# A change to a kernel

A Trainium2 kernel in raw Bass. Each change is traced through the code before it is run; then its result is given, and at the end why.

## The inputs

From the reference program:

~~~python
kernel_name = 'mk_adaln_ffn_d1_seqx_r4_26e5df'
_drawn_inputs = setup_inputs
def setup_inputs(seed: int=0):
    np.random.seed(seed)
    _w = jnp.asarray
    def _rec_inputs():
        import jax
        import jax.numpy as jnp
        _rk = jax.random.key(seed)
        x = -7.109e-05 + 0.9999 * jax.random.normal(jax.random.fold_in(_rk, 1), (128, 64, 1024), jnp.float32)
        _lenS = 64 - jax.random.randint(jax.random.fold_in(_rk, 7), (128,), 0, max(1, 64 // 4) + 1, jnp.int32)
        _lenS2 = 64 - jax.random.randint(jax.random.fold_in(_rk, 8), (128,), 0, max(1, 64 // 4) + 1, jnp.int32)
        itok_B_0_15 = jax.random.randint(jax.random.fold_in(_rk, 11), (128,), 0, 16, jnp.int32)
        return (x, itok_B_0_15)
    x, itok_B_0_15 = _rec_inputs()
    def _L0_cond_setup():
        import jax, jax.numpy as jnp
        import numpy as np
        B, C, T = (64, 64, 1024)
        S, D = (16, 64)
        key = jax.random.key(seed)
        k1, k2, k3 = jax.random.split(key, 3)
        x = jax.random.normal(k1, (B, C, T), dtype=jnp.float32)
        condition = jax.random.randint(k2, (B,), 0, S, dtype=jnp.int64)
        bound = float(np.sqrt(6.0 / C))
        weights = jax.random.uniform(k3, (S, C, D), dtype=jnp.float32, minval=-bound, maxval=bound)
        return {'x': x, 'condition': condition, 'weights': weights}
    _L0_cond_all = _L0_cond_setup()
    _L0_cond_in = {k: v for k, v in _L0_cond_all.items() if k in ('weights',)}
    del _L0_cond_all
    def _L0_ffn_setup():
        import jax, jax.numpy as jnp
        import numpy as np
        BATCH, TOK, DIM, OUT = (4, 512, 1024, 1024)
        E, R, TOP_K = (8, 16, 2)
        SCALING = 16.0 / R
        key = jax.random.key(seed)
        ks = jax.random.split(key, 6)
        return {'x': jax.random.normal(ks[0], (BATCH, TOK, DIM), dtype=jnp.float32), 'W_base': jax.random.normal(ks[1], (OUT, DIM), dtype=jnp.float32) / np.sqrt(DIM), 'b_base': jax.random.normal(ks[2], (OUT,), dtype=jnp.float32) * 0.01, 'W_gate': jax.random.normal(ks[3], (E, DIM), dtype=jnp.float32) * 0.01, 'A': jax.random.normal(ks[4], (E, R, DIM), dtype=jnp.float32) / np.sqrt(DIM), 'B': jax.random.normal(ks[5], (OUT, OUT // OUT * R * 0 + R), dtype=jnp.float32)[None].repeat(E, 0) * 0.0 + jax.random.normal(ks[5], (E, OUT, R), dtype=jnp.float32) * 0.02}
    _L0_ffn_all = _L0_ffn_setup()
    _L0_ffn_in = {k: v for k, v in _L0_ffn_all.items() if k in ('W_base', 'b_base', 'W_gate', 'A', 'B')}
    del _L0_ffn_all
    return {'x': x, 'itok_B_0_15': itok_B_0_15, 'L0_cond_weights': _L0_cond_in['weights'], 'L0_ffn_W_base': _L0_ffn_in['W_base'], 'L0_ffn_b_base': _L0_ffn_in['b_base'], 'L0_ffn_W_gate': _L0_ffn_in['W_gate'], 'L0_ffn_A': _L0_ffn_in['A'], 'L0_ffn_B': _L0_ffn_in['B']}
def setup_inputs(seed=0):
    import zlib
    import numpy as np
    out = dict(_drawn_inputs(seed))
    spreads = {}
    factors = {'L0_ffn_b_base': 8.0}
    for name, (base, spread) in spreads.items():
        noise = np.random.default_rng([zlib.crc32(name.encode()), seed]).standard_normal(out[name].shape)
        drawn = base * np.exp(spread * noise) if base else spread * noise
        out[name] = jnp.asarray(drawn.astype(out[name].dtype))
    for name, factor in factors.items():
        out[name] = (out[name] * factor).astype(out[name].dtype)
    return out
~~~

## The kernel

This version passes the check below.

~~~python
from contextlib import ExitStack
import concourse.bass as bass
from concourse import mybir
F32 = mybir.dt.float32
F32R = mybir.dt.float32r
I32 = mybir.dt.int32
U32 = mybir.dt.uint32
BF16 = mybir.dt.bfloat16
ALU = mybir.AluOpType
ACT = mybir.ActivationFunctionType
P = 128
BANK = 512
BASE_COLS = [226, 218, 290, 290]
X, Y = 0, 1
B11, B21, B22, NT4, T1, T2, T3 = range(7)
A11, A12, A21, A22 = range(4)
WARM_UP = 12
def adaln_ffn(nc, x, x_t, cond, cond_w, w_t, b_t, b_base, out):
    ROWS, T = x.shape
    C, S, D = cond_w.shape
    ER, O = b_t.shape
    COLS = w_t.shape[1]
    HG = COLS - O
    E = HG - ER
    RANK = ER // E
    TILES = ROWS // P
    KT = T // P
    KH = KT // 2
    PAIRS = TILES // 2
    NB = COLS // 4
    base_at = [sum(BASE_COLS[:c]) for c in range(4)]
    H0_AT = BASE_COLS[0]
    EH = ER // 2
    base_in = [0, EH + E, 0, 0]
    assert C == D == P // 2 and ER == P and E == 8 and sum(BASE_COLS) == O and H0_AT + EH == EH + E + BASE_COLS[1] == NB
    with ExitStack() as ctx:
        def sb(name, shape, dt=F32):
            return ctx.enter_context(nc.sbuf_tensor(name, shape, dt))
        def shared(name, other, shape):
            with nc.sbuf_tensor(name, shape, F32) as whole:
                pass
            return whole, sb(other, shape, F32R)
        def psum(name):
            return ctx.enter_context(nc.psum_tensor(name, [P, BANK], F32))
        def sem(name):
            return ctx.enter_context(nc.semaphore(name))
        cond_sb = sb("cond_sb", [1, cond.shape[1]], I32)
        table = sb("table", [P, S, 2, D], F32R)
        w_hi = sb("w_hi", [P, 2, 7, KH, NB], F32R)
        w_sum, w_lo = shared("w_sum", "w_lo", [P, 2, 7, KH, NB])
        b_hi = sb("b_hi", [P, O], F32R)
        b_raw, b_lo = shared("b_raw", "b_lo", [P, O])
        bias = sb("bias", [P, COLS])
        ident = sb("ident", [P, P])
        expert = sb("expert", [P, E])
        with nc.sbuf_tensor("table_raw", [P, S, D], F32) as table_raw:
            pass
        o_a = sb("o_sb0", [P, O])
        with nc.sbuf_tensor("a_hi2", [P, KH, P], F32R) as a21_hi, nc.sbuf_tensor("a_lo2", [P, KH, P], F32R) as a21_lo:
            pass
        o_sb = [o_a, sb("o_sb1", [P, O])]
        with nc.sbuf_tensor("zeros", [P, BANK], BF16) as zeros:
            pass
        hw, hwt_hi = shared("hw", "hwt_hi", [P, P])
        hwt_lo = sb("hwt_lo", [P, P], F32R)
        raw = [sb(f"raw{j}", [P, KH, P]) for j in range(4)]
        a_hi = [a21_hi if j == A21 else sb(f"a_hi{j}", [P, KH, P], F32R) for j in range(4)]
        a_lo = [a21_lo if j == A21 else sb(f"a_lo{j}", [P, KH, P], F32R) for j in range(4)]
        s_hi = [sb(f"s_hi{j}", [P, KH, P], F32R) for j in range(3)]
        s_sum, s_lo = zip(*[shared(f"s_sum{j}", f"s_lo{j}", [P, KH, P]) for j in range(3)])
        mix = [sb(f"mix{t}", [P, 2, P], F32R) for t in range(2)]
        z_hi_a = sb("z_hi0", [P, 2, NB], F32R)
        z_hi_b = sb("z_hi1", [P, 4, NB], F32R)
        z_sum, z_lo = zip(*[shared(f"z_sum{t}", f"z_lo{t}", [P, 4, NB]) for t in range(2)])
        top = sb("top", [P, 8])
        top_at = sb("top_at", [P, 8], U32)
        one = sb("one", [P, 2])
        e = sb("e", [P, 1])
        den = sb("den", [P, 1])
        e_inv = sb("e_inv", [P, 1])
        eq0 = sb("eq0", [P, E])
        ps_a = [psum(f"ps_a{s}") for s in range(2)]
        ps_b = [psum(f"ps_b{s}") for s in range(2)]
        ps_bank = [psum(f"ps_out{c}") for c in range(4)]
        ps_hwt = ps_bank[3][:, 0:P]
        ps_expert, ps_eq1, ps_route = (ps_bank[3][:, P + j * E:P + (j + 1) * E] for j in range(3))
        OUT3 = P + 4 * E
        ps_out = [ps_bank[c][:, 0:NB] for c in range(3)] + [ps_bank[3][:, OUT3:OUT3 + NB]]
        S2_AT, S3_AT, S1_AT = 0, 1, 2
        s2_hi, s2_lo, s2 = s_hi[S2_AT], s_lo[S2_AT], s_sum[S2_AT]
        s3_hi, s3_lo, s3 = s_hi[S3_AT], s_lo[S3_AT], s_sum[S3_AT]
        s1_hi, s1_lo, s1 = s_hi[S1_AT], s_lo[S1_AT], s_sum[S1_AT]
        last_hw, last_hwt_hi, last_hwt_lo = s3[:, 0, :], s3_hi[:, 0, :], s3_hi[:, 1, :]
        GROUPS = ("B11", "B21", "B12", "B22")
        SIDES = ("left", "right")
        s_cond_in = sem("cond_in")
        s_table_in = sem("table_in")
        s_b_in = sem("b_in")
        s_bias_in = sem("bias_in")
        s_w_in = {(g, s): [sem(f"{g}{s}_in{h}") for h in range(2)] for g in GROUPS for s in (X, Y)}
        s_one = sem("one_made")
        s_zeros = sem("zeros_made")
        s_warm = sem("exp_warm")
        s_mix_clear = sem("mix_clear")
        s_ident = sem("ident_made")
        s_iota = sem("iota_made")
        s_table_hi = sem("table_hi_made")
        s_table_lo = sem("table_lo_made")
        s_b_hi = sem("b_hi_made")
        s_b_lo = sem("b_lo_made")
        s_w0_hi = {g: sem(f"{g}_hi_made") for g in GROUPS}
        s_w0_lo = {g: sem(f"{g}_lo_made") for g in GROUPS}
        s_t_sum = {t: sem(f"T{t}_summed") for t in (1, 2, 3, 4)}
        s_t_hi = {t: sem(f"T{t}_hi_made") for t in (1, 2, 3, 4)}
        s_t_lo = {t: sem(f"T{t}_lo_made") for t in (1, 2, 3, 4)}
        s_first = [[sem(f"first_z{t}_{side}") for side in SIDES] for t in range(2)]
        s_b12_used = [sem(f"B12{s}_used") for s in range(2)]
        s_a11_used = sem("pair0_A11_used")
        s_raw_in = [sem(f"raw{j}_in") for j in range(4)]
        s_a_hi = [sem(f"a{j}_hi_ready") for j in range(4)]
        s_a_lo = [sem(f"a{j}_lo_ready") for j in range(4)]
        s_s_sum = {j: sem(f"S{j}_summed") for j in (1, 2, 3, 4)}
        s_s_hi = {j: sem(f"S{j}_hi_ready") for j in (1, 2, 3, 4)}
        s_s_lo = {j: sem(f"S{j}_lo_ready") for j in (1, 2, 3, 4)}
        s_p = {j: sem(f"P{j}_summed") for j in (1, 2, 3, 4, 5, 6, 7)}
        s_p1_out = sem("P1_copied")
        s_u2 = sem("P1_P6_added")
        s_u3 = sem("P1_P6_P7_added")
        s_z_sum = [[sem(f"z{t}_{side}_added") for side in SIDES] for t in range(2)]
        s_z_hi = [[sem(f"z{t}_{side}_hi_ready") for side in SIDES] for t in range(2)]
        s_z_lo = [[sem(f"z{t}_{side}_lo_ready") for side in SIDES] for t in range(2)]
        s_x_in = [sem(f"x_in{t}") for t in range(2)]
        s_seed = [sem(f"out_{side}_seeded") for side in SIDES]
        s_seed_last = sem("last_b_seeded")
        s_x_bias = [sem(f"x{t}_block3_bias_added") for t in range(2)]
        s_bias_clear = sem("bias_clear")
        s_opened = sem("out_banks_opened")
        s_mix_half = [sem(f"mix{t}_half_ready") for t in range(2)]
        s_mix = [sem(f"mix{t}_ready") for t in range(2)]
        s_mixed = [[sem(f"mixed{t}_{side}") for side in SIDES] for t in range(2)]
        s_h = sem("h_copied")
        s_top = sem("top_ready")
        s_top_at = sem("top_at_ready")
        s_expert = sem("expert_in_psum")
        s_eq = sem("eq_ready")
        s_e = sem("exp_ready")
        s_den = sem("den_ready")
        s_e_inv = sem("e_inv_ready")
        s_route = sem("route_ready")
        s_hw = sem("hw_ready")
        s_hwt = sem("hwt_ready")
        s_hwt_hi = sem("hwt_hi_ready")
        s_hwt_lo = sem("hwt_lo_ready")
        s_out_mm = [[sem(f"out{t}_{side}_summed") for side in SIDES] for t in range(2)]
        s_out = [[sem(f"out{t}_{side}_ready") for side in SIDES] for t in range(2)]
        s_stored = [sem(f"stored{t}") for t in range(2)]
        def base(c):
            return slice(base_at[c], base_at[c] + BASE_COLS[c])
        def blocks(p, c):
            return 2 * p + c % 2 + 1
        def upto(p, s):
            return 2 * p - 1 + s
        def base_of(tile, c):
            return tile[:, base_in[c]:base_in[c] + BASE_COLS[c]]
        def block_of(c):
            return slice(c * NB, (c + 1) * NB)
        def ks(h):
            return slice(2 * h, 2 * h + 2)
        def as_f32(tile):
            return tile.bitcast(F32)
        def z_hi(t, c):
            return z_hi_b[:, c] if t else z_hi_a[:, c % 2]
        def pairs(engine, first, step):
            first()
            with engine.Fori(2, PAIRS - 1) as p:
                step(p, False)
            step(PAIRS - 1, True)
        home = {"B11": T1, "B21": NT4, "B12": T3, "B22": T2}
        block = ctx.enter_context(nc.Block())
        @block.sync
        def _(sp):
            w_src = w_t.rearrange("(k p) n -> p k n", p=P)
            def load_w(g, s):
                half, c = {"B11": (0, s), "B21": (1, s), "B12": (0, 2 + s), "B22": (1, 2 + s)}[g]
                for h in range(2):
                    sp.dma_start(w_sum[:, s, home[g], ks(h), :],
                                 w_src[:, half * KH + 2 * h:half * KH + 2 * h + 2, block_of(c)])\
                        .then_inc(s_w_in[g, s][h], 16)
            def load_raw(p, j):
                tile, half = 2 * p + j // 2, j % 2
                src = x_t[tile] if isinstance(tile, int) else \
                    x_t[bass.ds(tile, 1)].rearrange("a p k r -> (a p) k r")
                sp.dma_start(raw[j][:], src[:, half * KH:(half + 1) * KH, :]).then_inc(s_raw_in[j], 16)
            def load_x(p, t):
                sp.dma_start(o_sb[t][:], x[bass.ds((2 * p + t) * P, P), :]).then_inc(s_x_in[t], 16)
            def store(p, t):
                sp.wait_ge(s_out[t][1], blocks(p, 3))
                sp.dma_start(out[bass.ds((2 * p + t) * P, P), :], o_sb[t][:]).then_inc(s_stored[t], 16)
            load_raw(0, A11)
            load_w("B11", X)
            load_raw(0, A21)
            load_w("B11", Y)
            load_raw(0, A12)
            load_w("B21", X)
            load_raw(0, A22)
            load_w("B21", Y)
            load_w("B12", X)
            for b in range(2):
                sp.dma_start(table_raw[b * C:(b + 1) * C], cond_w).then_inc(s_table_in, 16)
            load_w("B12", Y)
            for c in range(4):
                sp.dma_start(base_of(bias[:, block_of(c)], c),
                             b_base[:, base(c)].to_broadcast([P, BASE_COLS[c]])).then_inc(s_bias_in, 16)
            load_w("B22", X)
            sp.wait_ge(s_a_lo[A11], 1)
            load_raw(1, A11)
            sp.wait_ge(s_a_lo[A21], 1)
            load_raw(1, A21)
            load_w("B22", Y)
            sp.wait_ge(s_a_lo[A22], 1)
            load_raw(1, A22)
            sp.dma_start(b_raw[:], b_t).then_inc(s_b_in, 16)
            sp.wait_ge(s_a_lo[A12], 1)
            load_raw(1, A12)
            sp.wait_ge(s_table_lo, 1)
            load_x(0, 0)
            sp.wait_ge(s_b12_used[Y], 1)
            load_x(0, 1)
            def step(p, last, first=False):
                if first:
                    sp.wait_ge(s_a_lo[A11], 2)
                elif not last:
                    sp.wait_ge(s_s_sum[2], p)
                if not last:
                    load_raw(p + 1, A11)
                    load_raw(p + 1, A21)
                store(p - 1, 0)
                if not last:
                    sp.wait_ge(s_a_lo[A22], p + 1)
                    load_raw(p + 1, A22)
                sp.wait_ge(s_stored[0], 16 * p)
                load_x(p, 0)
                if not last:
                    sp.wait_ge(s_s_lo[4], p)
                    load_raw(p + 1, A12)
                store(p - 1, 1)
                sp.wait_ge(s_stored[1], 16 * p)
                load_x(p, 1)
            pairs(sp, lambda: step(1, False, True), step)
            for t, c in ((0, 0), (0, 1), (0, 2), (1, 0), (1, 1), (1, 2), (1, 3), (0, 3)):
                sp.wait_ge(s_out[t][c // 2], blocks(PAIRS - 1, c))
                sp.dma_start(out[(TILES - 2 + t) * P:(TILES - 1 + t) * P, base(c)], o_sb[t][:, base(c)])\
                    .then_inc(s_stored[t], 16)
            sp.wait_ge(s_stored[0], 16 * (PAIRS + 3))
            sp.wait_ge(s_stored[1], 16 * (PAIRS + 3))
        @block.gpsimd
        def _(pool):
            for t in range(2):
                pool.memset(as_f32(mix[t][:]), 0.0).then_inc(s_mix_clear, 1)
            pool.memset(ident[:], 0.0).then_inc(s_mix_clear, 1)
            pool.iota(expert[:], [[1, E]], base=0, channel_multiplier=0,
                      allow_small_or_imprecise_dtypes=True).then_inc(s_iota, 1)
            pool.wait_ge(s_mix_clear, 3)
            pool.affine_select(out=ident[:], in_=ident[:], compare_op=ALU.not_equal, fill=1.0, base=0,
                               pattern=[[-1, P]], channel_multiplier=1).then_inc(s_ident, 1)
            def a_rest(p, j):
                pool.wait_ge(s_a_hi[j], p + 1)
                pool.tensor_tensor(a_lo[j][:], raw[j][:], as_f32(a_hi[j][:]), ALU.subtract).then_inc(s_a_lo[j], 1)
            def s_rest(p, j, whole, hi, lo):
                pool.wait_ge(s_s_hi[j], p)
                pool.tensor_tensor(lo[:], whole, as_f32(hi[:]), ALU.subtract).then_inc(s_s_lo[j], 1)
            def sum_s1(p, early=False):
                pool.wait_ge(s_raw_in[A21], 16 * p + 16)
                pool.wait_ge(s_raw_in[A22], 16 * p + 16)
                if not early:
                    pool.wait_ge(s_p[5], upto(p - 1, Y))
                pool.tensor_tensor(s1[:], raw[A21][:], raw[A22][:], ALU.add).then_inc(s_s_sum[1], 1)
            def sum_s2(p, early=False):
                pool.wait_ge(s_s_sum[1], p)
                if not early:
                    pool.wait_ge(s_p[3], upto(p - 1, Y))
                pool.tensor_tensor(s2[:], s1[:], raw[A11][:],
                                   ALU.subtract).then_inc(s_s_sum[2], 1)
            def sum_s3(p, early=False):
                pool.wait_ge(s_raw_in[A11], 16 * p + 16)
                pool.wait_ge(s_raw_in[A21], 16 * p + 16)
                if not early:
                    pool.wait_ge(s_p[7], upto(p - 1, Y))
                pool.tensor_tensor(s3[:], raw[A11][:], raw[A21][:], ALU.subtract).then_inc(s_s_sum[3], 1)
            def sum_s4(p):
                pool.wait_ge(s_s_sum[2], p)
                pool.wait_ge(s_a_lo[A12], p + 1)
                pool.tensor_tensor(raw[A12][:], raw[A12][:], s2[:], ALU.subtract).then_inc(s_s_sum[4], 1)
            def fetch_mix(p, t):
                for b in range(2):
                    c = pool.value_load(cond_sb[0:1, bass.ds(p * 4 + t * 2 + b, 1)], min_val=0, max_val=S - 1)
                    part = slice(b * C, (b + 1) * C)
                    if b == 1:
                        pool.wait_ge(s_mix_half[t], p + 1)
                    pool.tensor_copy(mix[t][part, :, b * D:(b + 1) * D],
                                     table[part, bass.ds(c, 1), :, :].rearrange("p a h d -> p (a h) d"))\
                        .then_inc((s_mix_half, s_mix)[b][t], 1)
                pool.wait_ge(s_mix[t], p + 1)
            def x_bias(p, t):
                pool.wait_ge(s_x_in[t], 16 * p + 16)
                pool.tensor_tensor(o_sb[t][:, base(3)], o_sb[t][:, base(3)], bias[:, block_of(3)],
                                   ALU.add).then_inc(s_x_bias[t], 1)
            for j in (A11, A21, A12, A22):
                a_rest(0, j)
            sum_s3(1, True)
            s_rest(1, 3, s3[:], s3_hi, s3_lo)
            pool.wait_ge(s_cond_in, 16)
            pool.wait_ge(s_table_lo, 1)
            for t in range(2):
                fetch_mix(0, t)
            sum_s1(1, True)
            sum_s2(1, True)
            a_rest(1, A11)
            s_rest(1, 1, s1[:], s1_hi, s1_lo)
            a_rest(1, A12)
            sum_s4(1)
            s_rest(1, 2, s2[:], s2_hi, s2_lo)
            pool.wait_ge(s_bias_in, 64)
            x_bias(0, 0)
            x_bias(0, 1)
            def step(p, last):
                a_rest(p, A22)
                pool.wait_ge(s_mixed[0][1], blocks(p - 1, 3))
                fetch_mix(p, 0)
                if not last:
                    a_rest(p + 1, A11)
                pool.wait_ge(s_mixed[1][1], blocks(p - 1, 3))
                fetch_mix(p, 1)
                s_rest(p, 4, raw[A12][:], s2_hi, s2_lo)
                x_bias(p, 0)
                if last:
                    x_bias(p, 1)
                    return
                a_rest(p + 1, A12)
                sum_s3(p + 1)
                sum_s1(p + 1)
                s_rest(p + 1, 3, s3[:], s3_hi, s3_lo)
                sum_s2(p + 1)
                sum_s4(p + 1)
                s_rest(p + 1, 2, s2[:], s2_hi, s2_lo)
                s_rest(p + 1, 1, s1[:], s1_hi, s1_lo)
                x_bias(p, 1)
            pairs(pool, lambda: step(1, False), step)
        @block.scalar
        def _(act):
            act.dma_start(cond_sb[:], cond).then_inc(s_cond_in, 16)
            act.wait_ge(s_one, 1)
            act.activation(e[:], one[:, 0:1], ACT.Exp).then_inc(s_warm, 1)
            def a_top(p, j):
                act.wait_ge(s_raw_in[j], 16 * p + 16)
                act.copy(a_hi[j][:], raw[j][:]).then_inc(s_a_hi[j], 1)
            def sum_top(p, j, whole, hi):
                act.wait_ge(s_s_sum[j], p)
                act.copy(hi[:], whole).then_inc(s_s_hi[j], 1)
            def w_top(g, s, h):
                to = {"B11": B11, "B21": B21, "B12": T3, "B22": B22}[g]
                act.wait_ge(s_w_in[g, s][h], 16)
                act.copy(w_hi[:, s, to, ks(h), :], w_sum[:, s, home[g], ks(h), :]).then_inc(s_w0_hi[g], 1)
            def t_top(t, s, at_g):
                act.wait_ge(s_t_sum[t], s + 1)
                act.copy(w_hi[:, s, at_g], w_sum[:, s, at_g]).then_inc(s_t_hi[t], 1)
            def z_top(t, c, whole):
                act.copy(z_hi(t, c), whole).then_inc(s_z_hi[t][c // 2], 1)
            def first_top(t, c):
                act.wait_ge(s_first[t][c // 2], blocks(0, c))
                z_top(t, c, (ps_a, ps_b)[t][c % 2][:, 0:NB])
            def left_top(p, s):
                act.wait_ge(s_p[2], upto(p, s))
                z_top(0, s, ps_a[s][:, 0:NB])
            def added_top(p, t, c):
                act.wait_ge(s_z_sum[t][c // 2], upto(p, c % 2))
                z_top(t, c, z_sum[t][:, c])
            def p1_copy(p, s):
                act.wait_ge(s_p[1], upto(p, s))
                act.copy(z_sum[1][:, s], ps_a[s][:, 0:NB]).then_inc(s_p1_out, 1)
            def seed(p, t, c, first=False):
                if not first:
                    act.wait_ge(s_out[1 - t][c // 2], blocks(p + t - 1, c))
                act.copy(ps_out[c], bias[:, block_of(c)]).then_inc(s_seed[c // 2], 1)
            def exps(i):
                act.wait_ge(s_top, i + 1)
                act.activation(e[:], top[:, 0:1], ACT.Exp, bias=top[:, 1:2], scale=-1.0).then_inc(s_e, 1)
            def hwt_top(i):
                act.wait_ge(s_hwt, i + 1)
                to = last_hwt_hi if isinstance(i, int) and i == TILES - 1 else hwt_hi
                act.copy(to[:], ps_hwt).then_inc(s_hwt_hi, 1)
            a_top(0, A11)
            w_top("B11", X, 0)
            w_top("B11", X, 1)
            a_top(0, A21)
            w_top("B11", Y, 0)
            w_top("B11", Y, 1)
            a_top(0, A12)
            w_top("B21", X, 0)
            w_top("B21", X, 1)
            a_top(0, A22)
            w_top("B21", Y, 0)
            w_top("B21", Y, 1)
            first_top(0, 0)
            w_top("B12", X, 0)
            w_top("B12", X, 1)
            act.wait_ge(s_table_in, 32)
            act.copy(table[:, :, 0, :], table_raw[:]).then_inc(s_table_hi, 1)
            first_top(1, 0)
            w_top("B12", Y, 0)
            w_top("B12", Y, 1)
            first_top(0, 1)
            act.wait_ge(s_bias_clear, 1)
            act.wait_ge(s_opened, WARM_UP)
            act.wait_ge(s_bias_in, 64)
            for c in range(3):
                seed(0, 0, c, True)
            first_top(1, 1)
            w_top("B22", X, 0)
            w_top("B22", X, 1)
            sum_top(1, 3, s3[:], s3_hi)
            t_top(1, X, T1)
            w_top("B22", Y, 0)
            w_top("B22", Y, 1)
            exps(0)
            t_top(1, Y, T1)
            act.wait_ge(s_a11_used, 1)
            a_top(1, A11)
            act.wait_ge(s_b_in, 16)
            act.copy(b_hi[:], b_raw[:]).then_inc(s_b_hi, 1)
            sum_top(1, 1, s1[:], s1_hi)
            hwt_top(0)
            act.wait_ge(s_b12_used[X], 1)
            t_top(3, X, T3)
            act.wait_ge(s_b12_used[Y], 1)
            first_top(0, 2)
            t_top(2, X, T2)
            first_top(0, 3)
            a_top(1, A12)
            t_top(2, Y, T2)
            seed(0, 1, 0)
            seed(0, 1, 1)
            first_top(1, 2)
            sum_top(1, 2, s2[:], s2_hi)
            t_top(3, Y, T3)
            first_top(1, 3)
            exps(1)
            def step(p, last, first=False):
                a_top(p, A22)
                seed(p - 1, 1, 2)
                p1_copy(p, X)
                if first:
                    t_top(4, X, NT4)
                p1_copy(p, Y)
                if not last:
                    a_top(p + 1, A11)
                hwt_top(2 * p - 1)
                act.wait_ge(s_p[6], upto(p, Y))
                sum_top(p, 4, raw[A12][:], s2_hi)
                left_top(p, X)
                seed(p, 0, 0)
                seed(p, 0, 1)
                if first:
                    t_top(4, Y, NT4)
                left_top(p, Y)
                seed(p, 0, 2)
                if not last:
                    a_top(p + 1, A12)
                exps(2 * p)
                if not last:
                    sum_top(p + 1, 3, s3[:], s3_hi)
                    added_top(p, 1, 2)
                    hwt_top(2 * p)
                    sum_top(p + 1, 1, s1[:], s1_hi)
                    added_top(p, 1, 3)
                    added_top(p, 0, 2)
                    seed(p, 1, 0)
                    seed(p, 1, 1)
                    added_top(p, 0, 3)
                    sum_top(p + 1, 2, s2[:], s2_hi)
                    added_top(p, 1, 0)
                    added_top(p, 1, 1)
                    exps(2 * p + 1)
                else:
                    added_top(p, 1, 0)
                    hwt_top(2 * p)
                    added_top(p, 1, 1)
                    act.copy(ps_b[X][:, 0:NB], bias[:, block_of(2)]).then_inc(s_seed_last, 1)
                    added_top(p, 1, 2)
                    seed(p, 1, 0)
                    seed(p, 1, 1)
                    added_top(p, 1, 3)
                    exps(2 * p + 1)
                    added_top(p, 0, 2)
                    hwt_top(TILES - 1)
                    added_top(p, 0, 3)
            pairs(act, lambda: step(1, False, True), step)
        @block.vector
        def _(dve):
            dve.memset(zeros[:], 0.0).then_inc(s_zeros, 1)
            dve.memset(one[:], 1.0).then_inc(s_one, 1)
            dve.memset(bias[:, H0_AT:NB + base_in[1]], 0.0).then_inc(s_bias_clear, 1)
            def w_rest(g, s, h):
                hi, lo = {"B11": (w_hi[:, s, B11], w_lo[:, s, B11]), "B21": (w_hi[:, s, B21], w_lo[:, s, B21]),
                          "B12": (w_hi[:, s, T3], w_hi[:, s, T2]), "B22": (w_hi[:, s, B22], w_lo[:, s, B22])}[g]
                dve.wait_ge(s_w0_hi[g], 2 * s + h + 1)
                dve.tensor_tensor(lo[:, ks(h), :], w_sum[:, s, home[g], ks(h), :], as_f32(hi[:, ks(h), :]),
                                  ALU.subtract).then_inc(s_w0_lo[g], 1)
            def t_sum(t, s, to, one_at, other_at):
                dve.tensor_tensor(w_sum[:, s, to], w_sum[:, s, one_at], w_sum[:, s, other_at],
                                  ALU.subtract).then_inc(s_t_sum[t], 1)
            def t_rest(t, s, at_g):
                dve.wait_ge(s_t_hi[t], s + 1)
                dve.tensor_tensor(w_lo[:, s, at_g], w_sum[:, s, at_g], as_f32(w_hi[:, s, at_g]),
                                  ALU.subtract).then_inc(s_t_lo[t], 1)
            def z_rest(p, t, c, whole):
                dve.wait_ge(s_z_hi[t][c // 2], blocks(p, c))
                dve.tensor_tensor(z_lo[t][:, c], whole, as_f32(z_hi(t, c)), ALU.subtract).then_inc(s_z_lo[t][c // 2], 1)
            def first_rest(t, c):
                z_rest(0, t, c, (ps_a, ps_b)[t][c % 2][:, 0:NB])
            def left_rest(p, s):
                z_rest(p, 0, s, ps_a[s][:, 0:NB])
            def added_rest(p, t, c):
                z_rest(p, t, c, z_sum[t][:, c])
            def add(bank, other, to):
                return dve.tensor_tensor(to, bank[:, 0:NB], other, ALU.add)
            p1 = [z_sum[1][:, s] for s in range(2)]
            u2 = [z_sum[0][:, 2 + s] for s in range(2)]
            u3 = [z_sum[1][:, 2 + s] for s in range(2)]
            def add_u2(p, s):
                dve.wait_ge(s_p1_out, upto(p, s))
                dve.wait_ge(s_p[6], upto(p, s))
                add(ps_b[s], p1[s], u2[s]).then_inc(s_u2, 1)
            def add_u3(p, s):
                dve.wait_ge(s_p[7], upto(p, s))
                add(ps_b[s], p1[s], u3[s]).then_inc(s_u3, 1)
            def add_b_right(p, s):
                dve.wait_ge(s_p[5], upto(p, s))
                dve.wait_ge(s_u3, upto(p, s))
                add(ps_a[s], u3[s], u3[s]).then_inc(s_z_sum[1][1], 1)
            def add_a_right(p, s):
                dve.wait_ge(s_p[3], upto(p, s))
                dve.wait_ge(s_u2, upto(p, s))
                add(ps_a[s], u2[s], u2[s]).then_inc(s_z_sum[0][1], 1)
            def add_b_left(p, s):
                dve.wait_ge(s_p[4], upto(p, s))
                add(ps_b[s], p1[s], p1[s]).then_inc(s_z_sum[1][0], 1)
            def hwt_rest(i):
                dve.wait_ge(s_hwt_hi, i + 1)
                last = isinstance(i, int) and i == TILES - 1
                hi, lo = (last_hwt_hi, last_hwt_lo) if last else (hwt_hi, hwt_lo)
                dve.tensor_tensor(lo[:], ps_hwt, as_f32(hi[:]), ALU.subtract).then_inc(s_hwt_lo, 1)
            def output(p, t, c, bank=None):
                src = base_of(ps_out[c] if bank is None else bank, c)
                if c == 3:
                    dve.wait_ge(s_x_bias[t], p + 1)
                else:
                    dve.wait_ge(s_x_in[t], 16 * p + 16)
                dve.wait_ge(s_out_mm[t][c // 2], blocks(p, c))
                dve.tensor_tensor(o_sb[t][:, base(c)], src, o_sb[t][:, base(c)], ALU.add).then_inc(s_out[t][c // 2], 1)
            def rank_experts(p, t, to=None):
                i = 2 * p + t
                h_at = hw[:] if to is None else to
                logits = ps_out[1][:, EH:EH + E]
                dve.wait_ge(s_mixed[t][0], blocks(p, 1))
                dve.tensor_copy(h_at[:, EH:], ps_out[1][:, 0:EH]).then_inc(s_h, 1)
                dve.max(top[:], logits).then_inc(s_top, 1)
                dve.wait_ge(s_top, i + 1)
                dve.tensor_copy(h_at[:, 0:EH], ps_out[0][:, H0_AT:NB]).then_inc(s_h, 1)
                dve.max_index(top_at[:], top[:], logits).then_inc(s_top_at, 1)
                dve.wait_ge(s_top_at, i + 1)
                for eq, j in ((eq0[:], 0), (ps_eq1, 1)):
                    dve.tensor_tensor(eq, ps_expert, top_at[:, j:j + 1].to_broadcast([P, E]),
                                      ALU.is_equal).then_inc(s_eq, 1)
            def weigh_experts(p, t, to=None):
                i = 2 * p + t
                h_at = hw[:] if to is None else to
                dve.wait_ge(s_e, i + 1)
                dve.tensor_scalar(den[:], e[:], 1.0, None, ALU.add).then_inc(s_den, 1)
                dve.wait_ge(s_eq, 2 * i + 2)
                dve.scalar_tensor_tensor(ps_route, ps_eq1, e[:], eq0[:],
                                         ALU.mult, ALU.add).then_inc(s_route, 1)
                dve.wait_ge(s_den, i + 1)
                dve.reciprocal(e_inv[:], den[:]).then_inc(s_e_inv, 1)
                dve.wait_ge(s_h, 2 * i + 2)
                dve.wait_ge(s_route, i + 1)
                dve.wait_ge(s_e_inv, i + 1)
                dve.scalar_tensor_tensor(h_at.rearrange("p (e r) -> p e r", e=E),
                                         h_at.rearrange("p (e r) -> p e r", e=E), e_inv[:],
                                         ps_route.unsqueeze(2).to_broadcast([P, E, RANK]),
                                         ALU.mult, ALU.mult).then_inc(s_hw, 1)
            for g, s in (("B11", X), ("B11", Y), ("B21", X), ("B21", Y)):
                for h in range(2):
                    w_rest(g, s, h)
            first_rest(0, 0)
            w_rest("B12", X, 0)
            w_rest("B12", X, 1)
            first_rest(1, 0)
            dve.wait_ge(s_table_hi, 1)
            dve.tensor_tensor(table[:, :, 1, :], table_raw[:], as_f32(table[:, :, 0, :]),
                              ALU.subtract).then_inc(s_table_lo, 1)
            w_rest("B12", Y, 0)
            w_rest("B12", Y, 1)
            first_rest(0, 1)
            first_rest(1, 1)
            dve.wait_ge(s_iota, 1)
            dve.tensor_copy(ps_expert, expert[:]).then_inc(s_expert, 1)
            for s in range(2):
                dve.wait_ge(s_w0_lo["B11"], 2 * s + 2)
                dve.wait_ge(s_w0_lo["B12"], 2 * s + 2)
                t_sum(1, s, T1, T3, T1)
            def other_sums(s):
                dve.wait_ge(s_w0_lo["B22"], 2 * s + 2)
                t_sum(3, s, T3, T2, T3)
                dve.wait_ge(s_t_sum[1], s + 1)
                dve.wait_ge(s_t_sum[3], s + 1)
                t_sum(2, s, T2, T2, T1)
                dve.wait_ge(s_t_sum[2], s + 1)
                t_sum(4, s, NT4, NT4, T2)
            w_rest("B22", X, 0)
            w_rest("B22", X, 1)
            other_sums(X)
            dve.wait_ge(s_expert, 1)
            rank_experts(0, 0)
            w_rest("B22", Y, 0)
            w_rest("B22", Y, 1)
            weigh_experts(0, 0)
            other_sums(Y)
            dve.wait_ge(s_b_hi, 1)
            dve.tensor_tensor(b_lo[:], b_raw[:], as_f32(b_hi[:]), ALU.subtract).then_inc(s_b_lo, 1)
            hwt_rest(0)
            first_rest(0, 2)
            output(0, 0, 0)
            output(0, 0, 1)
            first_rest(0, 3)
            dve.wait_ge(s_t_sum[4], 1)
            t_rest(2, X, T2)
            first_rest(1, 2)
            output(0, 0, 2)
            dve.wait_ge(s_t_sum[4], 2)
            t_rest(2, Y, T2)
            first_rest(1, 3)
            output(0, 0, 3)
            rank_experts(0, 1)
            t_rest(3, X, T3)
            weigh_experts(0, 1)
            def step(p, last, first=False):
                hwt_rest(2 * p - 1)
                if first:
                    t_rest(3, Y, T3)
                add_u2(p, X)
                output(p - 1, 1, 0)
                add_u2(p, Y)
                output(p - 1, 1, 1)
                left_rest(p, X)
                output(p - 1, 1, 2)
                output(p - 1, 1, 3)
                left_rest(p, Y)
                if first:
                    t_rest(1, X, T1)
                add_u3(p, X)
                rank_experts(p, 0)
                add_u3(p, Y)
                weigh_experts(p, 0)
                if first:
                    t_rest(1, Y, T1)
                    t_rest(4, X, NT4)
                    t_rest(4, Y, NT4)
                if not last:
                    add_b_right(p, X)
                    added_rest(p, 1, 2)
                    hwt_rest(2 * p)
                    add_b_right(p, Y)
                    added_rest(p, 1, 3)
                    add_a_right(p, X)
                    output(p, 0, 0)
                    added_rest(p, 0, 2)
                    output(p, 0, 1)
                    add_a_right(p, Y)
                    added_rest(p, 0, 3)
                    add_b_left(p, X)
                    added_rest(p, 1, 0)
                    output(p, 0, 2)
                    add_b_left(p, Y)
                    output(p, 0, 3)
                    added_rest(p, 1, 1)
                    rank_experts(p, 1)
                    weigh_experts(p, 1)
                else:
                    add_b_left(p, X)
                    added_rest(p, 1, 0)
                    hwt_rest(2 * p)
                    add_b_left(p, Y)
                    added_rest(p, 1, 1)
                    add_b_right(p, X)
                    output(p, 0, 0)
                    output(p, 0, 1)
                    added_rest(p, 1, 2)
                    add_b_right(p, Y)
                    added_rest(p, 1, 3)
                    rank_experts(p, 1, last_hw)
                    add_a_right(p, X)
                    weigh_experts(p, 1, last_hw)
                    added_rest(p, 0, 2)
                    add_a_right(p, Y)
                    hwt_rest(TILES - 1)
                    added_rest(p, 0, 3)
                    output(p, 0, 2)
                    output(p, 1, 0)
                    output(p, 1, 1)
                    output(p, 1, 2, ps_b[X])
                    output(p, 1, 3, ps_b[Y])
                    output(p, 0, 3)
            pairs(dve, lambda: step(1, False, True), step)
        @block.tensor
        def _(pe):
            def product(bank, hi, lo, s, g, opens, halfway=None):
                u_hi, u_lo = w_hi[:, s, g], w_lo[:, s, g]
                for k in range(KH):
                    if k == KH // 2 and halfway:
                        halfway()
                    for q, (a, w) in enumerate(((hi, u_hi), (hi, u_lo), (lo, u_hi))):
                        mm = pe.matmul(bank[s][:, 0:NB], a[:, k, :], w[:, k, :],
                                       start=(opens and k == 0 and q == 0),
                                       stop=(k == KH - 1 and q == 2), skip_group_check=not opens)
                return mm
            def mix_block(p, t, c, bank=None):
                pe.wait_ge(s_z_lo[t][c // 2], blocks(p, c))
                pe.wait_ge(s_mix[t], p + 1)
                if c == 3:
                    pe.wait_ge(s_hwt_lo, 2 * p + t + 1)
                elif c == 2:
                    pe.wait_ge(s_seed[1] if bank is None else s_seed_last, 2 * p + t + 1 if bank is None else 1)
                else:
                    pe.wait_ge(s_seed[0], blocks(2 * p + t, c))
                for q, (m, z) in enumerate(((0, z_hi(t, c)), (0, z_lo[t][:, c]), (1, z_hi(t, c)))):
                    mm = pe.matmul(ps_out[c] if bank is None else bank[:, 0:NB], mix[t][:, m, :], z,
                                   start=(c == 3 and q == 0), stop=(q == 2), skip_group_check=True)
                mm.then_inc(s_mixed[t][c // 2], 1)
            def turn_hw(i):
                pe.wait_ge(s_hw, i + 1)
                source = last_hw if isinstance(i, int) and i == TILES - 1 else hw[:]
                pe.transpose(ps_hwt, source, ident[:]).then_inc(s_hwt, 1)
            def lora(t, c, bank=None, last=False):
                h_hi, h_lo = (last_hwt_hi, last_hwt_lo) if last else (hwt_hi, hwt_lo)
                to = base_of(ps_out[c] if bank is None else bank, c)
                for q, (h, b) in enumerate(((h_hi, b_hi), (h_hi, b_lo), (h_lo, b_hi))):
                    mm = pe.matmul(to, h[:], b[:, base(c)], start=False, stop=(q == 2), skip_group_check=True)
                mm.then_inc(s_out_mm[t][c // 2], 1)
            pe.wait_ge(s_zeros, 1)
            for j in range(WARM_UP):
                pe.matmul(ps_bank[j % 4][:], zeros[:, 0:P], zeros[:], start=True, stop=True).then_inc(s_opened, 1)
            def first_product(t, half, g, s, halfway=None):
                u_hi, u_lo = {"B11": (w_hi[:, s, B11], w_lo[:, s, B11]), "B21": (w_hi[:, s, B21], w_lo[:, s, B21]),
                              "B12": (w_hi[:, s, T3], w_hi[:, s, T2]), "B22": (w_hi[:, s, B22], w_lo[:, s, B22])}[g]
                a, bank = 2 * t + half, (ps_a, ps_b)[t][s]
                pe.wait_ge(s_a_lo[a], 1)
                for k in range(KH):
                    if k == KH // 2 and halfway:
                        halfway()
                    if k % 2 == 0:
                        pe.wait_ge(s_w0_lo[g], 2 * s + k // 2 + 1)
                    for q, (u, v) in enumerate(((a_hi, u_hi), (a_hi, u_lo), (a_lo, u_hi))):
                        mm = pe.matmul(bank[:, 0:NB], u[a][:, k, :], v[:, k, :],
                                       start=(half == 0 and k == 0 and q == 0),
                                       stop=(half == 1 and k == KH - 1 and q == 2))
                return mm
            for s in range(2):
                for t in range(2):
                    first_product(t, 0, "B11", s)
            for s in range(2):
                for t in range(2):
                    first_product(t, 1, "B21", s).then_inc(s_first[t][0], 1)
            pe.wait_ge(s_z_lo[0][0], blocks(0, 0))
            first_product(0, 0, "B12", X)
            pe.wait_ge(s_z_lo[1][0], blocks(0, 0))
            first_product(1, 0, "B12", X).then_inc(s_b12_used[X], 1)
            mix_block(0, 0, 0)
            pe.wait_ge(s_z_lo[0][0], blocks(0, 1))
            first_product(0, 0, "B12", Y).then_inc(s_a11_used, 1)
            mix_block(0, 0, 1)
            pe.wait_ge(s_z_lo[1][0], blocks(0, 1))
            first_product(1, 0, "B12", Y).then_inc(s_b12_used[Y], 1)
            first_product(0, 1, "B22", X).then_inc(s_first[0][1], 1)
            pe.wait_ge(s_ident, 1)
            turn_hw(0)
            first_product(0, 1, "B22", Y).then_inc(s_first[0][1], 1)
            pe.wait_ge(s_b_lo, 1)
            pe.wait_ge(s_hwt_lo, 1)
            lora(0, 0)
            lora(0, 1)
            first_product(1, 1, "B22", X).then_inc(s_first[1][1], 1)
            mix_block(0, 0, 2)
            lora(0, 2)
            first_product(1, 1, "B22", Y).then_inc(s_first[1][1], 1)
            mix_block(0, 0, 3)
            lora(0, 3)
            mix_block(0, 1, 0)
            def step(p, last, first=False):
                pe.wait_ge(s_a_lo[A11], p + 1)
                product(ps_a, a_hi[A11], a_lo[A11], X, B11, True, lambda: mix_block(p - 1, 1, 1)).then_inc(s_p[1], 1)
                product(ps_a, a_hi[A11], a_lo[A11], Y, B11, True).then_inc(s_p[1], 1)
                mix_block(p - 1, 1, 2)
                if first:
                    pe.wait_ge(s_t_lo[2], 1)
                pe.wait_ge(s_s_lo[2], p)
                product(ps_b, s2_hi, s2_lo, X, T2, True).then_inc(s_p[6], 1)
                turn_hw(2 * p - 1)
                if first:
                    pe.wait_ge(s_t_lo[2], 2)
                product(ps_b, s2_hi, s2_lo, Y, T2, True).then_inc(s_p[6], 1)
                mix_block(p - 1, 1, 3)
                pe.wait_ge(s_hwt_lo, 2 * p)
                lora(1, 0)
                lora(1, 1)
                pe.wait_ge(s_p1_out, upto(p, X))
                pe.wait_ge(s_a_lo[A12], p + 1)
                product(ps_a, a_hi[A12], a_lo[A12], X, B21, False).then_inc(s_p[2], 1)
                lora(1, 2)
                lora(1, 3)
                pe.wait_ge(s_p1_out, upto(p, Y))
                product(ps_a, a_hi[A12], a_lo[A12], Y, B21, False).then_inc(s_p[2], 1)
                if first:
                    pe.wait_ge(s_t_lo[3], 1)
                pe.wait_ge(s_s_lo[3], p)
                pe.wait_ge(s_u2, upto(p, X))
                product(ps_b, s3_hi, s3_lo, X, T3, False).then_inc(s_p[7], 1)
                mix_block(p, 0, 0)
                if first:
                    pe.wait_ge(s_t_lo[3], 2)
                pe.wait_ge(s_u2, upto(p, Y))
                product(ps_b, s3_hi, s3_lo, Y, T3, False, lambda: mix_block(p, 0, 1)).then_inc(s_p[7], 1)
                def p4(s, halfway=None):
                    if first:
                        pe.wait_ge(s_t_lo[4], s + 1)
                    pe.wait_ge(s_u3, upto(p, s))
                    product(ps_b, a_hi[A22], a_lo[A22], s, NT4, False, halfway).then_inc(s_p[4], 1)
                def p5(s, halfway=None):
                    if first:
                        pe.wait_ge(s_t_lo[1], s + 1)
                    product(ps_a, s1_hi, s1_lo, s, T1, True, halfway).then_inc(s_p[5], 1)
                def p3(s):
                    pe.wait_ge(s_z_sum[1][1], upto(p, s))
                    product(ps_a, s2_hi, s2_lo, s, B22, False).then_inc(s_p[3], 1)
                if not last:
                    pe.wait_ge(s_s_lo[1], p)
                    p5(X)
                    p5(Y, lambda: turn_hw(2 * p))
                    pe.wait_ge(s_s_lo[4], p)
                    p3(X)
                    pe.wait_ge(s_hwt_lo, 2 * p + 1)
                    lora(0, 0)
                    lora(0, 1)
                    p3(Y)
                    pe.wait_ge(s_a_lo[A22], p + 1)
                    p4(X)
                    mix_block(p, 0, 2)
                    lora(0, 2)
                    p4(Y)
                    mix_block(p, 0, 3)
                    lora(0, 3)
                    mix_block(p, 1, 0)
                else:
                    pe.wait_ge(s_a_lo[A22], p + 1)
                    p4(X)
                    p4(Y, lambda: turn_hw(2 * p))
                    pe.wait_ge(s_s_lo[1], p)
                    p5(X)
                    pe.wait_ge(s_hwt_lo, 2 * p + 1)
                    lora(0, 0)
                    lora(0, 1)
                    p5(Y)
                    mix_block(p, 1, 0)
                    mix_block(p, 1, 1)
                    pe.wait_ge(s_s_lo[4], p)
                    p3(X)
                    mix_block(p, 1, 2, ps_b[X])
                    p3(Y)
                    turn_hw(TILES - 1)
                    mix_block(p, 1, 3, ps_b[Y])
                    mix_block(p, 0, 2)
            pairs(pe, lambda: step(1, False, True), step)
            lora(0, 2)
            pe.wait_ge(s_hwt_lo, TILES)
            lora(1, 0, last=True)
            lora(1, 1, last=True)
            lora(1, 2, ps_b[X], True)
            mix_block(PAIRS - 1, 0, 3)
            lora(0, 3)
            lora(1, 3, ps_b[Y], True)
def kernel(x, itok_B_0_15, L0_cond_weights, L0_ffn_W_base, L0_ffn_b_base, L0_ffn_W_gate, L0_ffn_A, L0_ffn_B):
    import numpy as np
    import concourse.bacc as bacc
    from concourse.bass_utils import run_bass_kernel_spmd
    batches, channels, t = x.shape
    experts, rank, _ = L0_ffn_A.shape
    o = L0_ffn_W_base.shape[0]
    rows = np.reshape(x, (batches * channels, t))
    n0 = BASE_COLS[0]
    w_rows = [L0_ffn_W_base[:n0], np.reshape(L0_ffn_A, (experts * rank, t)), L0_ffn_W_gate, L0_ffn_W_base[n0:]]
    arrays = {
        "x": rows,
        "x_t": np.transpose(np.reshape(rows, (-1, P, t // P, P)), (0, 3, 2, 1)),
        "cond": np.reshape(itok_B_0_15, (1, batches)),
        "cond_w": np.transpose(L0_cond_weights, (1, 0, 2)),
        "w_t": np.transpose(np.concatenate(w_rows)),
        "b_t": np.reshape(np.transpose(L0_ffn_B, (0, 2, 1)), (experts * rank, o)),
        "b_base": np.reshape(L0_ffn_b_base, (1, o)),
    }
    nc = bacc.Bacc("TRN2", target_bir_lowering=False, num_devices=1)
    ins, args = {}, []
    for name, a in arrays.items():
        a = np.ascontiguousarray(a)
        ins[f"in_{name}"] = a
        args.append(nc.dram_tensor(f"in_{name}", a.shape, mybir.dt.from_np(a.dtype), kind="ExternalInput").ap())
    out = nc.dram_tensor("out_x", (batches * channels, o), F32, kind="ExternalOutput").ap()
    adaln_ffn(nc, *args, out)
    r = run_bass_kernel_spmd(nc, [ins], core_ids=[0])
    return np.reshape(r.results[0]["out_x"], (batches, channels, o))
~~~

## The check

Each version is built for the chip and then run in the instruction-level simulator with its race detector on. The run must end, and the outputs must be finite and agree with the reference within bounds. A version can fail by a data race, a semaphore race, a deadlock, NaN or inf, wrong values, a read of memory that it has not written, or a refusal by the build. The simulator fills memory that was never written with NaN and refuses most reads of bytes that still belong to an earlier tile. The race detector takes semaphore waits and drains, with what follows from them, as order. Queue order serves between TensorE's matmuls and transposes, except in the row-tile case below; on another engine it does not order a compute instruction's write after an earlier compute instruction's read, whatever the distance. It also counts as data races, when nothing orders them, two engines on one PSUM bank and 32-partition quadrant, reads included; two matmuls from different row tiles of one tiling mode into one bank and quadrant; and two Pool instructions in which different Q7 cores both read or both write the same 16 partitions, the cores being counted from each operand's start partition. A wait on an engine's compute instruction covers its earlier compute instructions. Most reads of SBUF or PSUM bytes last written under another tensor's name are refused, padding included.

## Change 1, to the kernel above

~~~diff
--- before.py
+++ after.py
@@ -307,14 +307,14 @@
                                    ALU.add).then_inc(s_x_bias[t], 1)
             for j in (A11, A21, A12, A22):
                 a_rest(0, j)
-            sum_s3(1, True)
-            s_rest(1, 3, s3[:], s3_hi, s3_lo)
             pool.wait_ge(s_cond_in, 16)
             pool.wait_ge(s_table_lo, 1)
             for t in range(2):
                 fetch_mix(0, t)
+            sum_s3(1, True)
             sum_s1(1, True)
             sum_s2(1, True)
+            s_rest(1, 3, s3[:], s3_hi, s3_lo)
             a_rest(1, A11)
             s_rest(1, 1, s1[:], s1_hi, s1_lo)
             a_rest(1, A12)
@@ -418,16 +418,14 @@
             first_top(1, 1)
             w_top("B22", X, 0)
             w_top("B22", X, 1)
-            sum_top(1, 3, s3[:], s3_hi)
-            t_top(1, X, T1)
             w_top("B22", Y, 0)
             w_top("B22", Y, 1)
             exps(0)
-            t_top(1, Y, T1)
+            act.wait_ge(s_b_in, 16)
+            act.copy(b_hi[:], b_raw[:]).then_inc(s_b_hi, 1)
             act.wait_ge(s_a11_used, 1)
             a_top(1, A11)
-            act.wait_ge(s_b_in, 16)
-            act.copy(b_hi[:], b_raw[:]).then_inc(s_b_hi, 1)
+            sum_top(1, 3, s3[:], s3_hi)
             sum_top(1, 1, s1[:], s1_hi)
             hwt_top(0)
             act.wait_ge(s_b12_used[X], 1)
@@ -438,11 +436,13 @@
             first_top(0, 3)
             a_top(1, A12)
             t_top(2, Y, T2)
+            t_top(1, X, T1)
             seed(0, 1, 0)
             seed(0, 1, 1)
             first_top(1, 2)
             sum_top(1, 2, s2[:], s2_hi)
             t_top(3, Y, T3)
+            t_top(1, Y, T1)
             first_top(1, 3)
             exps(1)
             def step(p, last, first=False):
@@ -605,7 +605,7 @@
             first_rest(1, 1)
             dve.wait_ge(s_iota, 1)
             dve.tensor_copy(ps_expert, expert[:]).then_inc(s_expert, 1)
-            for s in range(2):
+            def first_sum(s):
                 dve.wait_ge(s_w0_lo["B11"], 2 * s + 2)
                 dve.wait_ge(s_w0_lo["B12"], 2 * s + 2)
                 t_sum(1, s, T1, T3, T1)
@@ -617,18 +617,20 @@
                 t_sum(2, s, T2, T2, T1)
                 dve.wait_ge(s_t_sum[2], s + 1)
                 t_sum(4, s, NT4, NT4, T2)
+            first_sum(X)
             w_rest("B22", X, 0)
             w_rest("B22", X, 1)
-            other_sums(X)
             dve.wait_ge(s_expert, 1)
             rank_experts(0, 0)
             w_rest("B22", Y, 0)
             w_rest("B22", Y, 1)
             weigh_experts(0, 0)
-            other_sums(Y)
+            other_sums(X)
             dve.wait_ge(s_b_hi, 1)
             dve.tensor_tensor(b_lo[:], b_raw[:], as_f32(b_hi[:]), ALU.subtract).then_inc(s_b_lo, 1)
             hwt_rest(0)
+            first_sum(Y)
+            other_sums(Y)
             first_rest(0, 2)
             output(0, 0, 0)
             output(0, 0, 1)
@@ -781,9 +783,8 @@
             mix_block(0, 0, 1)
             pe.wait_ge(s_z_lo[1][0], blocks(0, 1))
             first_product(1, 0, "B12", Y).then_inc(s_b12_used[Y], 1)
-            first_product(0, 1, "B22", X).then_inc(s_first[0][1], 1)
             pe.wait_ge(s_ident, 1)
-            turn_hw(0)
+            first_product(0, 1, "B22", X, lambda: turn_hw(0)).then_inc(s_first[0][1], 1)
             first_product(0, 1, "B22", Y).then_inc(s_first[0][1], 1)
             pe.wait_ge(s_b_lo, 1)
             pe.wait_ge(s_hwt_lo, 1)
~~~

### Trace

1. The hunks.
- Pool: `sum_s3(1, True)` goes behind both `fetch_mix(0, t)`. `s_rest(1, 3, ...)` goes behind `sum_s2` (s3, s3_lo, `s_s_sum[3]`, `s_s_hi[3]`).
- ACT: the b_hi copy goes ahead of `a_top(1, A11)`, `sum_top(1, 3)` behind it. `t_top(1, X)` and `t_top(1, Y)` move later (w_hi slot T1).
- DVE: the loop over s becomes `first_sum(s)`. X runs before the B22 X rests; Y runs after `hwt_rest(0)`. `other_sums(X)` goes behind `weigh_experts(0, 0)`, `other_sums(Y)` behind `first_sum(Y)` (w_sum T1, T2, T3, NT4; `s_t_sum`).
- PE: `turn_hw(0)` becomes the halfway call of the B22 X product (bank ps_bank[3], `s_hwt`).

2. Pool. Does `sum_s2` still have raw[A11] of pair 1? `sum_s3` waits `s_raw_in[A11]` for 32 earlier on the same queue, so the load has landed. SP reloads raw[A11] for pair 2 only at `sp.wait_ge(s_a_lo[A11], 2)`, raised by `a_rest(1, A11)`, which follows both sums; a wait on it covers them. Closed.

3. Can Pool's `s_rest(1, 3)` hang? It needs ACT's `sum_top(1, 3)`, which stands behind `exps(0)`, `s_b_in` and `s_a11_used`.
- `exps(0)` needs `dve.max` in `rank_experts(0, 0)`, which waits `s_mixed[0][0]` for 2. PE's `mix_block(0, 0, 0)` and `(0, 0, 1)` need `s_mix[0]` at 1, from `fetch_mix(0, 0)`, now ahead of the s3 work.
- b_raw is loaded after `sp.wait_ge(s_a_lo[A22], 1)`, from Pool's first four rests.
- `s_a11_used` comes from PE's B12 Y product, after `mix_block(0, 0, 0)`.

No cycle.

4. PE. `turn_hw(0)` now runs at k = 2, ahead of the wait for `s_w0_lo["B22"]` at 2. It needs `s_hw` at 1, from `weigh_experts(0, 0)`. DVE's preceding `w_rest("B22", Y, ...)` needs only ACT's w_top copies, which precede `exps(0)`; none needs this product. The open sum is in ps_a[0] and the transpose writes ps_bank[3], so no first_mm clears it: the Trainium skill's PSUM page limits the cleared zone to the output's bank. DVE reads of bank 3 finish before `s_hw`; `hwt_top(0)` waits `s_hwt`. Closed.

5. ACT's later t_tops. Is T1 still whole when copied? `shared` lays w_lo over w_sum, but `t_rest(1, X, T1)` and its Y twin wait `s_t_hi[1]`, raised by these copies. `t_top(2, Y)` needs `s_t_sum[2]` at 2, from `other_sums(Y)`, which follows `hwt_rest(0)`; ACT has passed `hwt_top(0)` by then. `seed(0, 1, 0)` needs `output(0, 0, 0)`, which follows only `first_rest(0, 2)`, fed by the earlier `first_top(0, 2)`. No cycle.

6. DVE, side X. `first_sum(X)` issues w_sum[X, T1] = w_sum[X, T3] - w_sum[X, T1]. Then `w_rest("B22", X, 0)` and `(X, 1)` raise `s_w0_lo["B22"]` to 1 and 2. `other_sums(X)` waits it for 2 before `t_sum(3, X, T3, T2, T3)` overwrites T3. The increment to 2 belongs to an instruction later than `first_sum(X)`, and a wait on it covers the earlier read. Ordered.

7. DVE, side Y. What orders the overwrite of T3 here? The queue is now: `w_rest("B22", Y, 0)` and `(Y, 1)`, raising the semaphore to 3 and 4; `weigh_experts(0, 0)`; `other_sums(X)`; the b_lo subtract; `hwt_rest(0)`; then
`t_sum(1, s, T1, T3, T1)` with s = 1, reading w_sum[Y, T3];
`dve.wait_ge(s_w0_lo["B22"], 2 * s + 2)`, that is 4;
`t_sum(3, s, T3, T2, T3)`, writing w_sum[Y, T3].
Value 4 was raised before the T1 subtract was issued, so the wait passes at once and covers nothing of it. Before the change `t_sum(1, Y)` stood ahead of the B22 Y rests, and the same wait covered it.

8. Could another wait stand between? `dve.wait_ge(s_t_sum[1], s + 1)` comes only after `t_sum(3, ...)`, and guards T2. Nothing between the two subtracts depends on `s_t_sum[1]` at 2. The Vector page of the Trainium skill says its drain makes a start gap, not a visibility fence, and the check gives no order by DVE queue to a write after an earlier read. The read and the write cover the same bytes, [128, KH, NB] of slot T3, side Y. This is an unordered pair on every schedule.

9. The remaining sums: T2 waits `s_t_sum[1]` and `[3]` at 2, NT4 waits `s_t_sum[2]` at 2; both ordered. `t_rest(2, Y)` waits `s_t_sum[4]` at 2. Nothing further.

10. No hang or wrong increment appears. The one fault is certain: DVE's T3 write on side Y is not ordered behind the T1 subtract's read of T3. The values would probably be right, but the race detector should report it, so a data race is forecast.

Verdict before the run: it fails with a data race (chance of passing: 4 in 100).

### Result

The version passed the check.

## Why change 1 passed

A near version deadlocked:

~~~text
DeadlockException: Deadlock detected!
simulate(): machine quiescent with 23 timeline(s) still parked — deadlock:
  core 0 I-1060: parked on SemWait { wait: SyncWait { sync_type: semaphore, id: 231, ant_name: Some("hwt_hi_ready"), wait_mode: sem_ge_imm, wait_value: Some(1), wait_reg: None }, receive_overhead_ns: 7 }
  core 0 I-1753: parked on SemWait { wait: SyncWait { sync_type: semaphore, id: 232, ant_name: Some("hwt_lo_ready"), wait_mode: sem_ge_imm, wait_value: Some(1), wait_reg: None }, receive_overhead_ns: 29 }
[cut]
~~~

From that version to this one:

~~~diff
--- before.py
+++ after.py
@@ -421,12 +421,10 @@
             w_top("B22", Y, 0)
             w_top("B22", Y, 1)
-            t_top(1, X, T1)
             exps(0)
-            sum_top(1, 3, s3[:], s3_hi)
             act.wait_ge(s_b_in, 16)
             act.copy(b_hi[:], b_raw[:]).then_inc(s_b_hi, 1)
             act.wait_ge(s_a11_used, 1)
             a_top(1, A11)
-            t_top(1, Y, T1)
+            sum_top(1, 3, s3[:], s3_hi)
             sum_top(1, 1, s1[:], s1_hi)
             hwt_top(0)
@@ -439,4 +437,5 @@
             a_top(1, A12)
             t_top(2, Y, T2)
+            t_top(1, X, T1)
             seed(0, 1, 0)
             seed(0, 1, 1)
@@ -444,4 +443,5 @@
             sum_top(1, 2, s2[:], s2_hi)
             t_top(3, Y, T3)
+            t_top(1, Y, T1)
             first_top(1, 3)
             exps(1)
~~~

The easiest break is the ring between DVE and ACT. DVE now runs `first_sum(Y)` behind `hwt_rest(0)`, which waits `s_hwt_hi` for 1. Only ACT's `hwt_top(0)` raises that. So any ACT wait for `s_t_sum[1]` at 2 ahead of `hwt_top(0)` never ends.

The near version did this: `t_top(1, Y, T1)` stood after `a_top(1, A11)` and before `hwt_top(0)`. Its message shows a wait for "hwt_hi_ready" at 1, the one in `hwt_rest(0)`, and for "hwt_lo_ready" at 1, likely PE's wait before `lora(0, 0)`.

This version puts `t_top(1, Y, T1)` after `t_top(3, Y, T3)`, past `hwt_top(0)`. The rule comes from the code: a queue cannot pass a wait whose increment needs a later instruction of that queue. Side X was never in the ring, since `first_sum(X)` precedes `hwt_rest(0)`.

The trace's side-Y pair on slot T3 is real as program order: the subtract that reads it, then `t_sum(3, Y)` that rewrites it in place, with no fresh wait. In the earlier kernel the B22 Y increments came after that read, so the wait covered it. The run reports no race here, although the printed rule gives a write no queue order after an earlier read. Why it was not reported is not shown; the rewriting instruction also reads the same bytes itself, which may matter. The pass settles nothing about the chip.

The trace in hindsight. Step 10 went wrong as a forecast. Steps 7 and 8 correctly found that `dve.wait_ge(s_w0_lo["B22"], 2 * s + 2)` is already met at 4 on side Y, but step 10 called the fault certain and turned step 8's "unordered pair on every schedule" into a forecast report by the checker. It did not weigh that `w_sum[:, s, T3]` is both an input and the output of the second subtract. No printed line gives an order that the steps missed, so the printed rule and this result disagree, and the code alone does not settle why.

Step 5 rightly tied `s_t_sum[2]` at 2 to `hwt_rest(0)`, but left a wait open: it never set `t_top(1, Y, T1)`'s own `act.wait_ge(s_t_sum[t], s + 1)` against `hwt_top(0)`. The same argument closes it, since `first_sum(Y)` follows `hwt_rest(0)` too and the copy now stands after `hwt_top(0)`. Step 5 also said that `output(0, 0, 0)` "follows only" `first_rest(0, 2)`; in the DVE queue it also follows `hwt_rest(0)`, `first_sum(Y)` and `other_sums(Y)`, and it waits `s_out_mm[0][0]` from PE's `lora(0, 0)`. None of these needs an ACT instruction after `seed(0, 1, 0)`, so its conclusion stands. The other closures hold in the code.

To carry over. When a producer is moved behind a wait on another engine, check that every consumer on that engine moved behind the increment which meets the wait. A missing wait before an in-place rewrite is a risk to report, but in this run it was not reported as a race.
